# A change to a kernel

A Trainium2 kernel in raw Bass. Each change is traced through the code before it is run; then its result is given, and at the end why.

## The inputs

From the reference program:

~~~python
kernel_name = 'mk_audio_tower_d1_tok_audfeat512_r4_48f5ca'
~~~

The reference program's inputs, by name, type and shape:

~~~text
x: float32 [4, 32, 750]
L0_tok_W_ve: float32 [128, 32]
L0_tok_b_ve: float32 [128]
L0_tok_W_lin: float32 [128, 128]
L0_tok_b_lin: float32 [128]
L0_attn_basis: float32 [128, 128]
L0_attn_shared_q_w: float32 [128, 128]
L0_attn_shared_k_w: float32 [128, 128]
L0_attn_v_coeffs: float32 [128, 128]
L0_attn_o_coeffs: float32 [128, 128]
L0_attn_decay_logits: float32 [4]
L0_attn_out_scale: float32 []
L0_ffn_W1: float32 [128, 128]
L0_ffn_b1: float32 [128]
L0_ffn_W2: float32 [128, 128]
L0_ffn_b2: float32 [128]
~~~

## The kernel

This version passes the check below. Parts that the changes do not touch are left out, as marked.

~~~python
from contextlib import ExitStack
import concourse.bass as bass
from concourse import mybir
F32 = mybir.dt.float32
F32R = mybir.dt.float32r
ALU = mybir.AluOpType
ACT = mybir.ActivationFunctionType
B, CH, T = 4, 32, 750
D = 128
H, HD = 4, 32
C = 125
NC = T // C
W4 = B * C
STK = 3 * CH + 2
ALPHA = 0.1
EPS_LN = 1e-5
EPS_L2 = 1e-12
NBUF = 3
assert NC * C == T and B * CH == 128 and H * HD == D
def build(nc, x, W_ve, b_ve, W_lin, b_lin, basis, wq, wk, v_coeffs, o_coeffs, logits, out_scale,
          W1, b1, W2, b2, out):
    with ExitStack() as ctx:
        def sb(name, shape, dt=F32):
            return ctx.enter_context(nc.sbuf_tensor(name, shape, dt))
        def sem(name):
            return ctx.enter_context(nc.semaphore(name))
        IC = sb("ident_and_centring", [D, 2, D])
        ident, centre = IC[:, 0, :], IC[:, 1, :]
        block_mask = sb("block_mask", [D, H, HD])
        lo_rows = sb("lo_rows", [STK, 1])
        ones_blk = sb("ones_blk", [D, 2, B])
        w_lin = sb("w_lin", [D, D])
        ve_raw = sb("ve_raw", [D, CH + 1])
        VE = sb("ve_stack", [D, STK])
        BL = sb("b_lin_stack", [D, STK])
# ... lines 36 to 40 left out
        w_2 = sb("w_2", [D, D])
        b1_col = sb("b1_col", [D, 1])
        b2_row = sb("b2_row", [C, D])
        osc = sb("osc", [D, 1])
        b_lin_col = sb("b_lin_col", [D, 1])
        lin_T = sb("lin_T", [D, 2 * D])
        proj_T = sb("proj_T", [D, 3, STK])
        proj_rep = sb("proj_rep", [D, 3, B, CH])
        basis_ct = sb("basis_ct", [D, STK])
        tr4 = sb("tr4", [D, 4, D])
        w2_T = sb("w2_T", [D, D])
        o_T = sb("o_T", [D, D])
        w_hi = sb("w_hi", [STK, 4 * D], F32R)
        w_stk = sb("w_stk", [STK, 4 * D], F32R)
        Q0, K0, V0, H0 = 0, D, 2 * D, 3 * D
        gram = sb("gram", [D, 3, B, CH])
        gram_lin = sb("gram_lin", [D, 3])
        gram_c = sb("gram_c", [C, 3])
        lg_row = sb("lg_row", [C, H])
        lg_col = sb("lg_col", [D, 1])
        dec_row = sb("dec_row", [C, 3, H])
        dec_col = sb("dec_col", [D, 3])
        before = sb("before", [C, C])
# ... lines 64 to 66 left out
        qry_pow, chunk_pow = powers[:, C - 1::-1], powers[:, C:C + 1]
        table_in = sb("table_in", [D, 1])
        dmask = sb("dmask", [C, H, C])
        xt = sb("xt", [D, T])
        xd = sb("xd", [D, T])
        keep = sb("keep", [D, T])
        last10 = sb("last10", [D, 1])
        s_lr = sb("s_lr", [D, T])
        s_rl = sb("s_rl", [D, T])
        z = sb("z", [D, T])
        z_hi = sb("z_hi", [D, T], F32R)
        z_lo = sb("z_lo", [D, T], F32R)
        z_stk = sb("z_stk", [STK, NC, B, C], F32R)
        quad = sb("quad", [D, 3, T])
# ... lines 81 to 87 left out
        minus_half = sb("minus_half", [C, B])
# ... lines 89 to 93 left out
        qT = bufs("qT", [D, B, C])
        kT = [sb(f"kT{n}", [D, H, B, C]) for n in range(2)]
        q_dec = bufs("q_dec", [D, B, C])
        prob = [sb(f"prob{n}", [C, H, B, C]) for n in range(2)]
        rT = bufs("rT", [D, B, C])
        state = bufs("state", [D, B, D])
        state_m = bufs("state_m", [D, B, D])
        h2 = bufs("h2", [C, B, D])
        h2_b = bufs("h2_b", [C, B, D])
        bn6 = bufs("bn6", [C, B, 6])
        mv = bufs("mv", [C, B, 2])
        ve2 = bufs("ve2", [C, B])
        rstd2 = bufs("rstd2", [C, B])
# ... lines 107 to 110 left out
        kv_ps = ctx.enter_context(nc.psum_tensor("kv_ps", [128, 1024], F32))
        hx_ps, qr_ps, kf_ps, f2_ps, s0_ps, s1_ps = (
            ctx.enter_context(nc.psum_tensor(n, [128, 512], F32))
            for n in ("hx_ps", "qr_ps", "kf_ps", "f2_ps", "s0_ps", "s1_ps"))
        st_ps, at_ps = kv_ps[:, 0:512], kv_ps[:, 512:1024]
        sc_ps = [s0_ps, s1_ps]
        gram3 = at_ps[:, 0:3 * STK].rearrange("p (a b) -> p a b", a=3)
        x_in, lin_in, ve_in, bl_in, qk_in, bas_in, vo_in, f_in, row_in, dec_in = (
            sem(n) for n in ("x_in", "lin_in", "ve_in", "bl_in", "qk_in", "bas_in", "vo_in", "f_in",
                             "row_in", "dec_in"))
        pool_c, pool_pw, dv_c = sem("pool_c"), sem("pool_pw"), sem("dv_c")
        ident_ok, centre_ok, bl0_ok, lo_ok, mask_ok, tril_ok, ones_ok = (
            sem(n) for n in ("ident_ok", "centre_ok", "bl0_ok", "lo_ok", "mask_ok", "tril_ok", "ones_ok"))
        b1_in, osc_in, dec_u = sem("b1_in"), sem("osc_in"), sem("dec_u")
        one_ok, before_ok, table_ok, keypow_ps = (sem(n) for n in ("one_ok", "before_ok", "table_ok", "keypow_ps"))
        exp_ok, dec_ok, pow_ok, dmask_ok, keypow_ok, half_ok = (
            sem(n) for n in ("exp_ok", "dec_ok", "pow_ok", "dmask_ok", "keypow_ok", "half_ok"))
# ... lines 128 to 131 left out
        bct_ps, bct_ok, tr4_ps, tr4_ok, w2T_ps, w2T_ok, vo_ps, oT_ok = (
            sem(n) for n in ("bct_ps", "bct_ok", "tr4_ps", "tr4_ok", "w2T_ps", "w2T_ok", "vo_ps", "oT_ok"))
        rep_ok, kz_ok, whi_h, whi_qk, whi_v = (sem(n) for n in ("rep_ok", "kz_ok", "whi_h", "whi_qk", "whi_v"))
        whi_ok, wstk_ok = sem("whi_ok"), sem("wstk_ok")
        gram_ps, gramc_ps, gram_ok, gramc_ok = (
            sem(n) for n in ("gram_ps", "gramc_ps", "gram_ok", "gramc_ok"))
        z_ok, zhi_ok, zlo_ok, zstk_v, zstk_d, zstk_a, zone_ok = (
            sem(n) for n in ("z_ok", "zhi_ok", "zlo_ok", "zstk_v", "zstk_d", "zstk_a", "zone_ok"))
        quad_ps, quad_ok, ss_ps, ss_ok, pw_ok, scale_ok, stat_v = (
            sem(n) for n in ("quad_ps", "quad_ok", "ss_ps", "ss_ok", "pw_ok", "scale_ok", "stat_v"))
        (qkT_s, qT_ok, kT_ok, kv_s, kd_ok, vs_ok, h_s, h_ok, score_s, prob_ok, qd_ok, rT_s, rT_ok, st_s, st_ok,
         stm_ok, at_s, h2_ok, bn_ok, mv_ok, ve2_ok, rstd2_ok, xn_ok, xT_s, xT_ok, f1_s, gT_ok, h2b_ok, f2_s,
         y_ok) = (
            sem(n) for n in ("qkT_s", "qT_ok", "kT_ok", "kv_s", "kd_ok", "vs_ok", "h_s", "h_ok", "score_s",
                             "prob_ok", "qd_ok", "rT_s", "rT_ok", "st_s", "st_ok", "stm_ok", "at_s", "h2_ok",
                             "bn_ok", "mv_ok", "ve2_ok", "rstd2_ok", "xn_ok", "xT_s", "xT_ok", "f1_s", "gT_ok",
                             "h2b_ok", "f2_s", "y_ok"))
        out_ok = [sem(f"out_ok{n}") for n in range(NBUF)]
        HALF = T // 2
        HC = NC // 2
# ... lines 152 to 157 stand in the diff
            sp.dma_start(xt[:, :], x.rearrange("b c t -> (b c) t")).then_inc(x_in, 16)
            sp.dma_start(ve_raw[:, 0:CH], W_ve).then_inc(ve_in, 16)
            sp.dma_start(ve_raw[:, CH:CH + 1], b_ve.unsqueeze(1)).then_inc(ve_in, 16)
            sp.dma_start(wqk[:, 0:D], wq).then_inc(qk_in, 16)
            sp.dma_start(wqk[:, D:2 * D], wk).then_inc(qk_in, 16)
            sp.dma_start(w_basis[:, :], basis).then_inc(bas_in, 16)
            sp.dma_start(w_vc[:, :], v_coeffs).then_inc(vo_in, 16)
            sp.dma_start(w_oc[:, :], o_coeffs).then_inc(vo_in, 16)
            sp.dma_start(w_1[:, :], W1).then_inc(f_in, 16)
            sp.dma_start(w_2[:, :], W2).then_inc(f_in, 16)
            for part, src in enumerate((z_hi, z_lo, z_hi)):
                sp.wait_ge((zhi_ok, zlo_ok, zhi_ok)[part], 2)
                for b in range(B):
                    sp.dma_start(z_stk[part * CH:(part + 1) * CH, 0:NC - 1, b, :].bitcast(F32),
                                 src[CH * b:CH * b + CH, 0:(NC - 1) * C].bitcast(F32)
# ... lines 173 to 178 left out
            for part, b0 in enumerate((0, B // 2)):
                sp.wait_ge(y_ok, NC + part)
                sp.dma_start(out[b0:b0 + B // 2, 0:C, :].rearrange("b t f -> t b f"),
                             y[(NC - 1) % NBUF][:, b0:b0 + B // 2, :]).then_inc(out_ok[(NC - 1) % NBUF], 16)
            for n in range(NBUF):
                sp.wait_ge(out_ok[n], 16 * (NC // NBUF + (n == (NC - 1) % NBUF)))
        @block.gpsimd
        def _(pool):
            pool.memset(ident, 0.0).then_inc(pool_c, 1)
            pool.memset(BL[:, :], 0.0).then_inc(bl0_ok, 1)
            pool.wait_ge(pool_c, 1)
# ... lines 190 to 202 stand in the diff
                               pattern=[[-1, C]], channel_multiplier=1).then_inc(before_ok, 1)
            pool.memset(block_mask[:, :, :], 1.0).then_inc(pool_c, 1)
            pool.wait_ge(pool_c, 3)
            pool.affine_select(out=block_mask[:, :, :], in_=block_mask[:, :, :], compare_op=ALU.is_ge, fill=0.0,
                               base=0, pattern=[[-HD, H], [0, HD]], channel_multiplier=1).then_inc(pool_c, 1)
            pool.wait_ge(pool_c, 4)
# ... lines 209 to 257 stand in the diff
            act.dma_start(b_lin_col[:, 0:1], b_lin.unsqueeze(1)).then_inc(bl_in, 16)
            act.wait_ge(dv_c, 1)
            act.activation(table_in[:, :], xd[:, 0:1], ACT.Exp).then_inc(table_ok, 1)
            act.wait_ge(linT_ps, 1)
            act.activation(lin_T[:, :], kv_ps[:, 0:2 * D], ACT.Copy).then_inc(linT_ok, 1)
            act.wait_ge(projT_ps, 1)
            act.activation(proj_T[:, 0, :], hx_ps[:, 0:STK], ACT.Copy).then_inc(projT_ok, 1)
            act.wait_ge(hrep_ps, 1)
            act.activation(w_hi[:, H0:H0 + D], s1_ps[0:STK, 0:D], ACT.Copy).then_inc(whi_h, 1)
            act.wait_ge(qkrep_ps, 1)
            act.activation(w_hi[:, Q0:V0], qr_ps[0:STK, 0:2 * D], ACT.Copy).then_inc(whi_qk, 1)
            def q_out(i):
                act.wait_ge(qkT_s, 2 * i + 1)
                if i >= NBUF:
                    act.wait_ge(qd_ok, i - NBUF)
# ... lines 273 to 285 stand in the diff
            def h_out(i):
                act.wait_ge(h_s, i + 1)
                if i >= NBUF:
                    act.wait_ge(h2_ok, B * (i - NBUF + 1))
                act.activation(h_tok[i % NBUF][:, :, :].rearrange("p b f -> p (b f)"), hx_ps[0:C, :], ACT.Copy)\
                    .then_inc(h_ok, 1)
            def r_out(i):
                act.wait_ge(rT_s, i + 1)
                if i >= NBUF:
                    act.wait_ge(at_s, i - NBUF + 1)
                act.activation(rT[i % NBUF][:, :, :].rearrange("p b t -> p (b t)"), qr_ps[:, 0:W4], ACT.Copy)\
                    .then_inc(rT_ok, 1)
            def ffn_in(i, part=None):
                n, (ps, b0, b1) = i % NBUF, span(hx_ps, sc_ps[0], part)
                act.wait_ge(xT_s, i + 1 + (part or 0))
                if i >= NBUF:
                    act.wait_ge(f1_s, i - NBUF + 1)
                act.activation(xT[n][:, b0:b1, :].rearrange("p b t -> p (b t)"), ps[:, b0 * C:b1 * C], ACT.Copy)\
                    .then_inc(xT_ok, 1)
            def ffn_gelu(i, part=None):
                n, (ps, b0, b1) = i % NBUF, span(kf_ps, sc_ps[1], part)
                act.wait_ge(f1_s, i + 1 + (part or 0))
                if i == 0:
                    act.wait_ge(b1_in, 16)
                if i >= NBUF:
                    act.wait_ge(f2_s, i - NBUF + 1)
                act.activation(gT[n][:, b0:b1, :].rearrange("p b t -> p (b t)"), ps[:, b0 * C:b1 * C], ACT.Gelu,
                               bias=b1_col[:, 0:1]).then_inc(gT_ok, 1)
# ... lines 314 to 317 left out
            act.activation(basis_ct[:, :], f2_ps[:, 0:STK], ACT.Copy).then_inc(bct_ok, 1)
            act.wait_ge(zhi_ok, 1)
            for b in range(B):
                act.activation(z_stk[2 * CH:3 * CH, NC - 1, b, :],
                               z_hi[CH * b:CH * b + CH, (NC - 1) * C:T].bitcast(F32), ACT.Copy)\
                    .then_inc(zstk_a, 1)
            act.wait_ge(dec_in, 32)
# ... lines 325 to 342 stand in the diff
            q_out(1)
            k_out(1)
            for i in range(1, NC):
                h_out(i)
                ffn_in(i - 1)
                ffn_gelu(i - 1)
                r_out(i)
                if i < NC - 1:
                    q_out(i + 1)
                    k_out(i + 1)
# ... lines 353 to 355 left out
        @block.vector
        def _(dve):
            dve.memset(xd[:, 0:1], 0.0).then_inc(dv_c, 1)
            dve.memset(lo_rows[:, :], 0.0).then_inc(lo_ok, 1)
            dve.wait_ge(lo_ok, 1)
            dve.memset(lo_rows[2 * CH:3 * CH, :], -1.0).then_inc(lo_ok, 1)
            dve.memset(keep[:, :], 1.0 - ALPHA).then_inc(dv_c, 1)
# ... lines 363 to 370 stand in the diff
                              ALU.mult).then_inc(ve_ok, 1)
            dve.tensor_copy(VE[:, 3 * CH:STK], ve_raw[:, CH:CH + 1].broadcast_to([D, 2])).then_inc(ve_ok, 1)
# ... lines 373 to 380 stand in the diff
            dve.wait_ge(dv_c, 4)
            dve.tensor_tensor_scan(s_rl[:, ::-1], keep[:, :], xd[:, ::-1], last10[:, 0:1], ALU.mult,
# ... lines 383 to 394 stand in the diff
                for b in range(B):
                    dve.tensor_copy(z_stk[part * CH:(part + 1) * CH, NC - 1, b, :],
                                    src[CH * b:CH * b + CH, (NC - 1) * C:T].bitcast(F32)).then_inc(zstk_v, 1)
            def stack_w(ps, c0, c1, hi_ok):
                dve.wait_ge(hi_ok, 1)
                dve.scalar_tensor_tensor(out=w_stk[:, c0:c1], in0=w_hi[:, c0:c1].bitcast(F32),
                                         scalar=lo_rows[:, 0:1], in1=ps, op0=ALU.mult, op1=ALU.add)\
                    .then_inc(wstk_ok, 1)
            dve.wait_ge(lo_ok, 3)
            stack_w(qr_ps[0:STK, 0:2 * D], Q0, V0, whi_qk)
            stack_w(s1_ps[0:STK, 0:D], H0, H0 + D, whi_h)
            dve.wait_ge(qkT_ps, 1)
            dve.tensor_copy(proj_T[:, 1:3, :].rearrange("p a b -> p (a b)"), at_ps[:, 0:2 * STK])\
# ... lines 408 to 410 left out
            dve.tensor_copy(proj_rep[:, :, :, :], proj_T[:, :, 0:CH].unsqueeze(2).broadcast_to([D, 3, B, CH]))\
                .then_inc(rep_ok, 1)
            dve.wait_ge(exp_ok, 2)
            dve.tensor_scalar(dec_row[:, 1, :], dec_row[:, 0, :], 1.0, None, ALU.add).then_inc(dec_u, 1)
            dve.tensor_scalar(dec_col[:, 1:2], dec_col[:, 0:1], 1.0, None, ALU.add).then_inc(dec_u, 1)
            dve.wait_ge(dec_u, 2)
            dve.reciprocal(dec_row[:, 2, :], dec_row[:, 1, :]).then_inc(dec_ok, 1)
            dve.reciprocal(dec_col[:, 2:3], dec_col[:, 1:2]).then_inc(dec_ok, 1)
            dve.wait_ge(dec_ok, 2)
            dve.wait_ge(before_ok, 1)
            dve.wait_ge(one_ok, 2)
            for h in range(H):
                ins = dve.tensor_tensor_scan(dmask[:, h, ::-1], dec_row[:, 2, h:h + 1].broadcast_to([C, C]),
                                             before[:, ::-1], 0.0, ALU.mult, ALU.add)
# ... lines 425 to 431 stand in the diff
            for a in range(3):
                dve.tensor_tensor(gram[:, a, :, :], gram3[:, a, 0:CH].unsqueeze(1).broadcast_to([D, B, CH]),
                                  block_mask[:, :, :], ALU.mult).then_inc(gram_ok, 1)
            dve.tensor_scalar(gram_lin[:, :], gram3[:, :, 3 * CH], 2.0, None, ALU.mult).then_inc(gram_ok, 1)
            dve.tensor_scalar(gram_c[:, 0:1], at_ps[0:C, 3 * STK:3 * STK + 1], 1.0 / D, EPS_LN, ALU.mult, ALU.add)\
                .then_inc(gram_ok, 1)
            dve.tensor_copy(gram_c[:, 1:3], at_ps[0:C, 3 * STK + 1:3 * STK + 3]).then_inc(gram_ok, 1)
            def quads(half):
                first = 3 * (1 - half)
                for a in range(3):
                    dve.wait_ge(quad_ps, first + a + 1)
                    dve.scalar_tensor_tensor(out=quad[:, a, half * HALF:(half + 1) * HALF],
                                             in0=quad_bank[half][a][:, 0:HALF], scalar=gram_lin[:, a:a + 1],
                                             in1=z[:, half * HALF:(half + 1) * HALF], op0=ALU.add,
                                             op1=ALU.mult).then_inc(quad_ok, 1)
            def sums(half):
                dve.wait_ge(ss_ps, 2 - half)
                for a in range(3):
                    at = (half * 3 + a) * HC * B
                    dve.tensor_scalar(ss[:, a, half, :], hx_ps[0:C, at:at + HC * B], gram_c[:, a:a + 1],
                                      EPS_LN if a == 0 else 0.0, ALU.add, ALU.max).then_inc(ss_ok, 1)
            def scales(half):
# ... lines 454 to 457 left out
                rb = rstd[:, half, :].unsqueeze(1).broadcast_to([C, 2, HC * B])
                dve.tensor_tensor(nrm2[:, :, half, :], nrm[:, 1:3, half, :], rb, ALU.mult).then_inc(stat_v, 1)
# ... lines 460 to 465 left out
                dve.tensor_tensor(sc_qk[:, :, half, :], rec[:, :, half, :], rb, ALU.mult).then_inc(stat_v, 1)
                dve.wait_ge(stat_v, k + 5)
                dve.tensor_tensor(sc_v[:, half, :], sc_qk[:, 1, half, :], rstd[:, half, :], ALU.mult)\
                    .then_inc(scale_ok, 1)
            kv = kv_ps[0:C, :].rearrange("p (b f) -> p b f", b=B)
            def probs(i, h):
                if h == 0 and i == 0:
                    dve.wait_ge(dmask_ok, 1)
                if h == 0 and i >= 2:
                    dve.wait_ge(rT_s, i - 1)
                dve.wait_ge(score_s, H * i + h + 1)
                dve.tensor_tensor(prob[i % 2][:, h, :, :],
                                  sc_ps[h % 2][0:C, 0:W4].rearrange("p (b t) -> p b t", b=B),
                                  dmask[:, h, :].unsqueeze(1).broadcast_to([C, B, C]), ALU.mult)\
                    .then_inc(prob_ok, 1)
            def keys(i):
                n = i % NBUF
                dve.wait_ge(kv_s, 2 * i + 2)
                if i == 0:
                    dve.wait_ge(keypow_ok, 1)
                if i >= NBUF:
                    dve.wait_ge(st_s, i - NBUF + 1)
                dve.tensor_tensor(k_dec[n][:, :, :], kv[:, :, 0:D],
                                  key_pow[:, :].unsqueeze(1).broadcast_to([C, B, D]), ALU.mult).then_inc(kd_ok, 1)
            def values(i):
# ... lines 491 to 493 left out
                if i >= NBUF:
                    dve.wait_ge(rT_s, i - NBUF + 1)
                dve.tensor_tensor(v_sc[n][:, :, :], kv[:, :, D:2 * D],
                                  sc_v[:, c // HC, (c % HC) * B:(c % HC) * B + B].unsqueeze(2)
                                  .broadcast_to([C, B, D]), ALU.mult).then_inc(vs_ok, 1)
            def carry_on(i):
                dve.wait_ge(st_s, i + 1)
                new = state[i % NBUF][:, :, :].rearrange("p b f -> p (b f)")
                if i >= NBUF:
                    dve.wait_ge(stm_ok, i - NBUF + 1)
                if i == 0:
                    dve.tensor_copy(new, st_ps).then_inc(st_ok, 1)
                else:
                    dve.wait_ge(st_ok, i)
                    dve.wait_ge(pow_ok, 1)
                    dve.scalar_tensor_tensor(
                        out=new, in0=state[(i - 1) % NBUF][:, :, :].rearrange("p b f -> p (b f)"),
                        scalar=chunk_pow, in1=st_ps, op0=ALU.mult, op1=ALU.add).then_inc(st_ok, 1)
# ... lines 512 to 578 stand in the diff
        def _(pe):
            pe.wait_ge(lin_in, 16)
            pe.wait_ge(centre_ok, 1)
            pe.matmul(kv_ps[:, 0:2 * D], w_lin[:, :], IC[:, :, :].rearrange("p a b -> p (a b)"),
                      start=True, stop=True).then_inc(linT_ps, 1)
            pe.wait_ge(linT_ok, 1)
            pe.wait_ge(ve_ok, 2)
            pe.wait_ge(bl0_ok, 2)
            pe.matmul(hx_ps[:, 0:STK], lin_T[:, D:2 * D], VE[:, :], start=True, stop=False)
            pe.matmul(hx_ps[:, 0:STK], centre, BL[:, :], start=False, stop=True).then_inc(projT_ps, 1)
            pe.matmul(s1_ps[0:STK, 0:D], VE[:, :], lin_T[:, 0:D], start=True, stop=False)
            pe.matmul(s1_ps[0:STK, 0:D], BL[:, :], ident, start=False, stop=True).then_inc(hrep_ps, 1)
            pe.wait_ge(projT_ok, 1)
            pe.wait_ge(qk_in, 32)
            pe.matmul(qr_ps[0:STK, 0:2 * D], proj_T[:, 0, :], wqk[:, :], start=True, stop=True)\
                .then_inc(qkrep_ps, 1)
            pe.wait_ge(bas_in, 16)
            pe.matmul(f2_ps[:, 0:STK], w_basis[:, :], proj_T[:, 0, :], start=True, stop=True)\
                .then_inc(bct_ps, 1)
            pe.matmul(at_ps[:, 0:STK], wqk[:, 0:D], proj_T[:, 0, :], start=True, stop=True)
            pe.matmul(at_ps[:, STK:2 * STK], wqk[:, D:2 * D], proj_T[:, 0, :], start=True, stop=True)\
                .then_inc(qkT_ps, 1)
            def forms():
                pe.wait_ge(rep_ok, 1)
                for a in range(3):
                    pe.matmul(at_ps[:, a * STK:(a + 1) * STK], proj_rep[:, a, :, :].rearrange("p b c -> p (b c)"),
                              proj_T[:, a, :], start=True, stop=True)
                for a in range(3):
                    ins = pe.matmul(at_ps[0:C, 3 * STK + a:3 * STK + a + 1],
                                    proj_T[:, a, 3 * CH:3 * CH + 1].broadcast_to([D, C]),
                                    proj_T[:, a, 3 * CH:3 * CH + 1], start=True, stop=True)
                ins.then_inc(gram_ps, 1)
            def quads(half):
                if half == 1:
                    pe.wait_ge(gram_ok, 6)
                    pe.wait_ge(qT_ok, 1)
                    pe.wait_ge(kT_ok, H)
# ... lines 616 to 622 left out
            def sums(half):
                if half == 1:
                    pe.wait_ge(ones_ok, 2)
                    pe.wait_ge(h_ok, 1)
                else:
                    pe.wait_ge(ss_ok, 3)
                for a in range(3):
                    pe.wait_ge(quad_ok, 3 * (1 - half) + a + 1)
                    for c in range(HC):
                        at = ((half * 3 + a) * HC + c) * B
                        first = half * HALF + c * C
                        ins = pe.matmul(hx_ps[0:C, at:at + B], quad[:, a, first:first + C],
                                        ones_blk[:, min(a, 1), :], start=True, stop=True)
                ins.then_inc(ss_ps, 1)
            def project_q(i):
                if i > 0:
                    pe.wait_ge(rT_ok, i)
                pe.matmul(qr_ps[:, 0:W4], w_stk[:, Q0:Q0 + D],
                          z_stk[:, NC - 1 - i, :, :].rearrange("p b t -> p (b t)"),
                          start=True, stop=True).then_inc(qkT_s, 1)
            def project_k(i):
                if i > 1:
                    pe.wait_ge(gT_ok, i - 1)
                pe.matmul(kf_ps[:, 0:W4], w_stk[:, K0:K0 + D],
                          z_stk[:, NC - 1 - i, :, :].rearrange("p b t -> p (b t)"),
                          start=True, stop=True).then_inc(qkT_s, 1)
            def project_kv(i):
# ... lines 650 to 655 stand in the diff
                for b in range(B):
                    if b == 2 and i == 0:
                        pe.wait_ge(gram_ok, 6)
                    if b == 2 and i > 0:
                        pe.wait_ge(h2_ok, B * i)
                    ins = pe.matmul(kv_ps[0:C, b * 2 * D:(b + 1) * 2 * D], z_stk[:, c, b, :],
                                    w_stk[:, K0:K0 + 2 * D], start=True, stop=True)
                    if b % 2:
                        ins.then_inc(kv_s, 1)
            def project_h(i):
                c = NC - 1 - i
                if i == 1:
                    pe.wait_ge(ss_ok, 6)
                if i > 1:
                    pe.wait_ge(xT_ok, i - 1)
                for b in range(B):
                    ins = pe.matmul(hx_ps[0:C, b * D:(b + 1) * D], z_stk[:, c, b, :],
                                    w_stk[:, H0:H0 + D], start=True, stop=True)
                ins.then_inc(h_s, 1)
# ... lines 675 to 682 stand in the diff
                for b in range(B):
                    ins = pe.matmul(sc_ps[h % 2][0:C, b * C:(b + 1) * C], kT[i % 2][:, h, b, :],
                                    qT[i % NBUF][:, b, :], start=True, stop=True)
                ins.then_inc(score_s, 1)
            def recall(i):
                pe.wait_ge(qd_ok, i)
                pe.wait_ge(stm_ok, i)
                for b in range(B):
                    pe.matmul(qr_ps[:, b * C:(b + 1) * C], state_m[(i - 1) % NBUF][:, b, :],
                              q_dec[i % NBUF][:, b, :], start=(b == 0), stop=False, skip_group_check=True)
            def retrieve(i):
                n = i % NBUF
                pe.wait_ge(vs_ok, i + 1)
                for b in range(B):
                    if b == 0:
                        pe.wait_ge(prob_ok, H * (i + 1))
                    for h in range(H):
                        cols = slice(h * HD, (h + 1) * HD)
                        ins = pe.matmul(qr_ps[cols, b * C:(b + 1) * C], v_sc[n][:, b, cols],
                                        prob[i % 2][:, h, b, :], start=(i == 0 and b == 0),
                                        stop=(b == B - 1), skip_group_check=True)
                ins.then_inc(rT_s, 1)
            def carry(i):
                n = i % NBUF
                pe.wait_ge(kd_ok, i + 1)
                pe.wait_ge(vs_ok, i + 1)
                for b in range(B):
                    ins = pe.matmul(st_ps[:, b * D:(b + 1) * D], k_dec[n][:, b, :], v_sc[n][:, b, :],
                                    start=True, stop=True)
                ins.then_inc(st_s, 1)
            def attention_out(i):
                n = i % NBUF
                pe.wait_ge(rT_ok, i + 1)
# ... lines 716 to 722 stand in the diff
                for b in range(b0, b1):
                    pe.wait_ge(xn_ok, B * i + b + 1)
                    ins = pe.transpose(ps[:, b * C:(b + 1) * C], xn[n][:, b, :], ident[0:C, 0:C])
                ins.then_inc(xT_s, 1)
            def ffn_1(i, part=None):
                n, (ps, b0, b1) = i % NBUF, span(kf_ps, sc_ps[1], part)
                pe.wait_ge(xT_ok, i + 1 + (part or 0))
                pe.matmul(ps[:, b0 * C:b1 * C], tr4[:, 3, :], xT[n][:, b0:b1, :].rearrange("p b t -> p (b t)"),
                          start=True, stop=True).then_inc(f1_s, 1)
            def ffn_2(i, part=None):
                n, (ps, b0, b1) = i % NBUF, span(f2_ps, qr_ps, part)
                pe.wait_ge(gT_ok, i + 1 + (part or 0))
                if i > 0:
                    pe.wait_ge(y_ok, i)
                for b in range(b0, b1):
# ... lines 738 to 777 stand in the diff
            for i in range(1, NC):
# ... lines 779 to 789 stand in the diff
                    carry(i)
                    project_q(i + 1)
                ffn_2(i - 1)
                if i < NC - 1:
                    project_k(i + 1)
                attention_out(i)
            for part in range(2):
                ffn_turn(NC - 1, part)
            for part in range(2):
                ffn_1(NC - 1, part)
            for part in range(2):
                ffn_2(NC - 1, part)
# ... lines 802 to 804 left out
def kernel(**inputs):
# ... lines 806 to 817 left out
    args.append(nc.dram_tensor("out_dram", (B, T, D), _mybir.dt.from_np(_np.dtype("float32")),
# ... lines 819 to 822 left out
~~~

## The check

Each version is built for the chip and then run in the instruction-level simulator with its race detector on. The run must end, and the outputs must be finite and agree with the reference within bounds. A version can fail by a data race, a semaphore race, a deadlock, NaN or inf, wrong values, a read of memory that it has not written, or a refusal by the build. The simulator fills memory that was never written with NaN and refuses most reads of bytes that still belong to an earlier tile.

## Change 1, to the kernel above

~~~diff
--- before.py
+++ after.py
@@ -152,6 +152,8 @@
         quad_bank = {1: [qr_ps, kf_ps, f2_ps], 0: [kf_ps, f2_ps, s0_ps]}
         def span(whole, other, part):
             return (whole, 0, B) if part is None else ((whole, other)[part], part * B // 2, (part + 1) * B // 2)
+        def batches(part):
+            return (0, B) if part is None else (part * B // 2, (part + 1) * B // 2)
         block = ctx.enter_context(nc.Block())
         @block.sync
         def _(sp):
@@ -190,13 +192,12 @@
             pool.affine_select(out=ident, in_=ident, compare_op=ALU.not_equal, fill=1.0, base=0,
                                pattern=[[-1, D]], channel_multiplier=1).then_inc(ident_ok, 1)
             pool.wait_ge(ident_ok, 1)
-            pool.tensor_scalar(centre, ident, -1.0 / D, None, ALU.add).then_inc(centre_ok, 1)
+            pool.memset(z_stk[3 * CH:STK, NC - 1, :, :].bitcast(F32), 1.0).then_inc(zone_ok, 1)
             pool.dma_start(lg_row[:, :], logits.unsqueeze(0).broadcast_to([C, H])).then_inc(dec_in, 16)
             pool.dma_start(lg_col[:, :], logits.unsqueeze(1).unsqueeze(2).broadcast_to([H, HD, 1]))\
                 .then_inc(dec_in, 16)
-            pool.dma_start(osc[:, :], out_scale.unsqueeze(0).broadcast_to([D, 1])).then_inc(osc_in, 16)
-            pool.dma_start(b1_col[:, :], b1.unsqueeze(1)).then_inc(b1_in, 16)
-            pool.dma_start(b2_row[:, :], b2.unsqueeze(0).broadcast_to([C, D])).then_inc(row_in, 16)
+            pool.wait_ge(zone_ok, 1)
+            pool.memset(kT[0][:, :, :, :], 0.0).then_inc(kz_ok, 1)
             pool.memset(before[:, :], 0.0).then_inc(pool_c, 1)
             pool.wait_ge(pool_c, 2)
             pool.affine_select(out=before[:, :], in_=before[:, :], compare_op=ALU.not_equal, fill=1.0, base=-1,
@@ -209,49 +210,63 @@
             pool.affine_select(out=block_mask[:, :, :], in_=block_mask[:, :, :], compare_op=ALU.is_ge, fill=0.0,
                                base=HD - 1, pattern=[[HD, H], [0, HD]], channel_multiplier=-1)\
                 .then_inc(mask_ok, 1)
+            pool.dma_start(osc[:, :], out_scale.unsqueeze(0).broadcast_to([D, 1])).then_inc(osc_in, 16)
+            pool.dma_start(b1_col[:, :], b1.unsqueeze(1)).then_inc(b1_in, 16)
             pool.wait_ge(f_in, 32)
             for w in (w_1, w_2):
                 pool.affine_select(out=w[:, :], in_=w[:, :], compare_op=ALU.is_ge, fill=0.0, base=0,
                                    pattern=[[-1, D]], channel_multiplier=1).then_inc(tril_ok, 1)
-            pool.wait_ge(tril_ok, 2)
-            pool.memset(z_stk[3 * CH:STK, :, :, :].bitcast(F32), 1.0).then_inc(zone_ok, 1)
-            pool.wait_ge(zone_ok, 1)
-            pool.memset(kT[0][:, :, :, :], 0.0).then_inc(kz_ok, 1)
+            pool.dma_start(b2_row[:, :], b2.unsqueeze(0).broadcast_to([C, D])).then_inc(row_in, 16)
             pool.wait_ge(mask_ok, 1)
             pool.tensor_copy(ones_blk[:, 1, :], block_mask[:, :, 0]).then_inc(ones_ok, 1)
             pool.tensor_scalar(ones_blk[:, 0, :], block_mask[:, :, 0], 1.0 / D, None, ALU.mult)\
                 .then_inc(ones_ok, 1)
             pool.memset(minus_half[:, :], -0.5).then_inc(half_ok, 1)
+            pool.wait_ge(ones_ok, 2)
+            pool.wait_ge(half_ok, 1)
+            pool.memset(z_stk[3 * CH:STK, 0:NC - 1, :, :].bitcast(F32), 1.0).then_inc(zone_ok, 1)
+            pool.wait_ge(zone_ok, 2)
             pool.memset(kT[1][:, :, :, :], 0.0).then_inc(kz_ok, 1)
-            for i in range(NC):
+            def distance(i):
                 n = i % NBUF
-                if i > 0:
-                    pool.wait_ge(qT_ok, i + 1)
-                    pool.wait_ge(pow_ok, 1)
-                    if i > NBUF:
-                        pool.wait_ge(rT_s, i - NBUF + 1)
-                    pool.tensor_tensor(q_dec[n][:, :, :], qT[n][:, :, :],
-                                       qry_pow.unsqueeze(1).broadcast_to([D, B, C]),
-                                       ALU.mult).then_inc(qd_ok, 1)
-                if i < NC - 1:
-                    pool.wait_ge(st_ok, i + 1)
-                    if i >= NBUF:
-                        pool.wait_ge(rT_s, i - NBUF + 2)
-                    pool.tensor_tensor(state_m[n][:, :, :], state[n][:, :, :],
-                                       block_mask[:, :, :].rearrange("p h d -> p (h d)").unsqueeze(1)
-                                       .broadcast_to([D, B, D]), ALU.mult).then_inc(stm_ok, 1)
-                pool.wait_ge(mv_ok, B * (i + 1))
-                pool.tensor_scalar(ve2[n][:, :], mv[n][:, :, 1], EPS_LN, None, ALU.add).then_inc(ve2_ok, 1)
-                pool.wait_ge(ve2_ok, i + 1)
-                pool.wait_ge(half_ok, 1)
-                pool.tensor_tensor(rstd2[n][:, :], ve2[n][:, :], minus_half[:, :], ALU.pow)\
+                pool.wait_ge(qT_ok, i + 1)
+                pool.wait_ge(pow_ok, 1)
+                if i > NBUF:
+                    pool.wait_ge(rT_s, i - NBUF + 1)
+                pool.tensor_tensor(q_dec[n][:, :, :], qT[n][:, :, :],
+                                   qry_pow.unsqueeze(1).broadcast_to([D, B, C]), ALU.mult).then_inc(qd_ok, 1)
+            def mask_state(i):
+                n = i % NBUF
+                pool.wait_ge(st_ok, i + 1)
+                if i >= NBUF:
+                    pool.wait_ge(rT_s, i - NBUF + 2)
+                pool.tensor_tensor(state_m[n][:, :, :], state[n][:, :, :],
+                                   block_mask[:, :, :].rearrange("p h d -> p (h d)").unsqueeze(1)
+                                   .broadcast_to([D, B, D]), ALU.mult).then_inc(stm_ok, 1)
+            def rsqrt(i, part=None):
+                n, (b0, b1) = i % NBUF, batches(part)
+                pool.wait_ge(mv_ok, B * i + b1)
+                pool.tensor_scalar(ve2[n][:, b0:b1], mv[n][:, b0:b1, 1], EPS_LN, None, ALU.add).then_inc(ve2_ok, 1)
+                pool.wait_ge(ve2_ok, i + 1 + (part or 0))
+                pool.tensor_tensor(rstd2[n][:, b0:b1], ve2[n][:, b0:b1], minus_half[:, b0:b1], ALU.pow)\
                     .then_inc(rstd2_ok, 1)
+            def add_b2(i, part=None):
+                n, (b0, b1) = i % NBUF, batches(part)
                 pool.wait_ge(row_in, 16)
                 if i >= NBUF:
                     pool.wait_ge(y_ok, i - NBUF + 1)
-                pool.tensor_tensor(h2_b[n][:, :, :], h2[n][:, :, :],
-                                   b2_row[:, :].unsqueeze(1).broadcast_to([C, B, D]), ALU.add)\
+                pool.tensor_tensor(h2_b[n][:, b0:b1, :], h2[n][:, b0:b1, :],
+                                   b2_row[:, :].unsqueeze(1).broadcast_to([C, b1 - b0, D]), ALU.add)\
                     .then_inc(h2b_ok, 1)
+            for i in range(NC - 1):
+                mask_state(i)
+                distance(i + 1)
+                rsqrt(i)
+                add_b2(i)
+            for part in range(2):
+                rsqrt(NC - 1, part)
+            for part in range(2):
+                add_b2(NC - 1, part)
         @block.scalar
         def _(act):
             act.dma_start(w_lin[:, :], W_lin).then_inc(lin_in, 16)
@@ -273,13 +288,13 @@
                     act.wait_ge(score_s, H * (i - NBUF + 1))
                 act.activation(qT[i % NBUF][:, :, :].rearrange("p b t -> p (b t)"), qr_ps[:, 0:W4], ACT.Copy)\
                     .then_inc(qT_ok, 1)
-            def k_out(i):
+            def k_out(i, heads=range(H)):
                 act.wait_ge(qkT_s, 2 * i + 2)
                 if i < 2:
                     act.wait_ge(kz_ok, i + 1)
                 else:
                     act.wait_ge(score_s, H * (i - 1))
-                for h in range(H):
+                for h in heads:
                     rows = slice(h * HD, (h + 1) * HD)
                     act.activation(kT[i % 2][rows, h, :, :].rearrange("p b t -> p (b t)"), kf_ps[rows, 0:W4],
                                    ACT.Copy).then_inc(kT_ok, 1)
@@ -325,18 +340,19 @@
             act.activation(dec_row[:, 0, :], lg_row[:, :], ACT.Exp, scale=-1.0).then_inc(exp_ok, 1)
             act.activation(dec_col[:, 0:1], lg_col[:, :], ACT.Exp, scale=-1.0).then_inc(exp_ok, 1)
             q_out(0)
+            k_out(0, range(0, H // 2))
             act.wait_ge(tr4_ps, 1)
-            act.activation(tr4[:, :, :].rearrange("p a b -> p (a b)"), s0_ps[:, :], ACT.Copy)\
+            act.activation(tr4[:, :, :].rearrange("p a b -> p (a b)"), st_ps, ACT.Copy)\
                 .then_inc(tr4_ok, 1)
             act.wait_ge(vo_ps, 1)
             act.activation(w_hi[:, V0:H0], f2_ps[0:STK, 0:D], ACT.Copy).then_inc(whi_v, 1)
-            k_out(0)
             h_out(0)
             act.wait_ge(vo_ps, 2)
             act.wait_ge(osc_in, 16)
             act.activation(o_T[:, :], kv_ps[:, 0:D], ACT.Copy, scale=osc[:, 0:1]).then_inc(oT_ok, 1)
             act.wait_ge(w2T_ps, 1)
-            act.activation(w2_T[:, :], s0_ps[:, 0:D], ACT.Copy).then_inc(w2T_ok, 1)
+            act.activation(w2_T[:, :], kv_ps[:, D:2 * D], ACT.Copy).then_inc(w2T_ok, 1)
+            k_out(0, range(H // 2, H))
             roots(1)
             r_out(0)
             roots(0)
@@ -363,8 +379,11 @@
             dve.memset(first_one[:, 1:C + 1], 0.0).then_inc(one_ok, 1)
             dve.memset(first_one[:, 0:1], 1.0).then_inc(one_ok, 1)
             dve.wait_ge(ident_ok, 1)
+            dve.tensor_scalar(centre, ident, -1.0 / D, None, ALU.add).then_inc(centre_ok, 1)
             dve.tensor_scalar(lo_rows[3 * CH:STK, :], ident[3 * CH:STK, STK - 1:STK], -1.0, None, ALU.mult)\
                 .then_inc(lo_ok, 1)
+            dve.wait_ge(x_in, 16)
+            dve.tensor_tensor(xd[:, 1:T], xt[:, 1:T], xt[:, 0:T - 1], ALU.subtract).then_inc(dv_c, 1)
             dve.wait_ge(ve_in, 32)
             dve.tensor_scalar(VE[:, 0:3 * CH].rearrange("p (a c) -> p a c", a=3),
                               ve_raw[:, 0:CH].unsqueeze(1).broadcast_to([D, 3, CH]), 0.5 * ALPHA, None,
@@ -373,8 +392,6 @@
             dve.wait_ge(bl_in, 16)
             dve.wait_ge(bl0_ok, 1)
             dve.tensor_copy(BL[:, 3 * CH:STK], b_lin_col[:, 0:1].broadcast_to([D, 2])).then_inc(bl0_ok, 1)
-            dve.wait_ge(x_in, 16)
-            dve.tensor_tensor(xd[:, 1:T], xt[:, 1:T], xt[:, 0:T - 1], ALU.subtract).then_inc(dv_c, 1)
             dve.wait_ge(dv_c, 3)
             dve.tensor_scalar(last10[:, :], xd[:, T - 1:T], 1.0 / ALPHA, None, ALU.mult).then_inc(dv_c, 1)
             dve.tensor_tensor_scan(s_lr[:, :], keep[:, :], xd[:, :], 0.0, ALU.mult, ALU.add).then_inc(dv_c, 1)
@@ -383,12 +400,12 @@
                                    ALU.add).then_inc(dv_c, 1)
             dve.wait_ge(dv_c, 6)
             def split_z(t0, t1, k):
-                dve.tensor_tensor(z[:, t0:t1], s_lr[:, t0:t1], s_rl[:, t0:t1], ALU.add).then_inc(z_ok, 1)
                 dve.wait_ge(z_ok, k)
                 dve.tensor_copy(z_hi[:, t0:t1], z[:, t0:t1]).then_inc(zhi_ok, 1)
                 dve.wait_ge(zhi_ok, k)
                 dve.tensor_tensor(z_lo[:, t0:t1], z[:, t0:t1], z_hi[:, t0:t1].bitcast(F32), ALU.subtract)\
                     .then_inc(zlo_ok, 1)
+            dve.tensor_tensor(z[:, T - C:T], s_lr[:, T - C:T], s_rl[:, T - C:T], ALU.add).then_inc(z_ok, 1)
             split_z(T - C, T, 1)
             for part, src in ((0, z_hi), (1, z_lo)):
                 dve.wait_ge((zhi_ok, zlo_ok)[part], 1)
@@ -425,7 +442,7 @@
             ins.then_inc(dmask_ok, 1)
             dve.tensor_tensor_scan(powers[:, :], dec_col[:, 2:3].broadcast_to([D, C + 1]), first_one[:, :],
                                    0.0, ALU.mult, ALU.add).then_inc(pow_ok, 1)
-            split_z(0, T - C, 2)
+            dve.tensor_tensor(z[:, 0:T - C], s_lr[:, 0:T - C], s_rl[:, 0:T - C], ALU.add).then_inc(z_ok, 1)
             stack_w(f2_ps[0:STK, 0:D], V0, H0, whi_v)
             dve.wait_ge(gram_ps, 1)
             dve.wait_ge(mask_ok, 1)
@@ -512,67 +529,76 @@
             def last_sum(i, part=None):
                 n, (ps, b0, b1) = i % NBUF, span(f2_ps, qr_ps, part)
                 dve.wait_ge(f2_s, i + 1 + (part or 0))
-                dve.wait_ge(h2b_ok, i + 1)
+                dve.wait_ge(h2b_ok, i + 1 + (part or 0))
                 if i >= NBUF:
                     dve.wait_ge(out_ok[n], 16 * (i // NBUF))
                 dve.tensor_tensor(y[n][:, b0:b1, :], ps[0:C, b0 * D:b1 * D].rearrange("p (b f) -> p b f", f=D),
                                   h2_b[n][:, b0:b1, :], ALU.add).then_inc(y_ok, 1)
-            def residual(i):
-                n, c = i % NBUF, NC - 1 - i
-                dve.wait_ge(at_s, i + 1)
+            def residual(i, part=None):
+                n, c, (b0, b1) = i % NBUF, NC - 1 - i, batches(part)
+                dve.wait_ge(at_s, i + 1 + (part or 0))
                 dve.wait_ge(h_ok, i + 1)
                 if i >= NBUF:
                     dve.wait_ge(h2b_ok, i - NBUF + 1)
-                for b in range(B):
+                for b in range(b0, b1):
                     at = (c % HC) * B + b
                     dve.scalar_tensor_tensor(out=h2[n][:, b, :], in0=at_ps[0:C, b * D:(b + 1) * D],
                                              scalar=sc_qk[:, 0, c // HC, at:at + 1],
                                              in1=h_tok[n][:, b, :], op0=ALU.mult, op1=ALU.add)\
                         .then_inc(h2_ok, 1)
-                for b in range(B):
+            def statistics(i, part=None):
+                n, (b0, b1) = i % NBUF, batches(part)
+                for b in range(b0, b1):
                     dve.wait_ge(h2_ok, B * i + b + 1)
                     dve.bn_stats(bn6[n][:, b, :], h2[n][:, b, :]).then_inc(bn_ok, 1)
-                for b in range(B):
+                for b in range(b0, b1):
                     dve.wait_ge(bn_ok, B * i + b + 1)
                     dve.bn_aggr(mv[n][:, b, :], bn6[n][:, b, :]).then_inc(mv_ok, 1)
-            def normed(i):
-                n = i % NBUF
-                dve.wait_ge(rstd2_ok, i + 1)
+            def normed(i, part=None):
+                n, (b0, b1) = i % NBUF, batches(part)
+                dve.wait_ge(rstd2_ok, i + 1 + (part or 0))
                 if i >= NBUF:
                     dve.wait_ge(xT_s, i - NBUF + 1)
-                for b in range(B):
+                for b in range(b0, b1):
                     dve.tensor_scalar(xn[n][:, b, :], h2[n][:, b, :], mv[n][:, b, 0:1], rstd2[n][:, b:b + 1],
                                       ALU.subtract, ALU.mult).then_inc(xn_ok, 1)
             probs(0, 0)
             probs(0, 1)
             dve.wait_ge(keypow_ps, 1)
             dve.tensor_copy(key_pow[:, :], f2_ps[0:C, 0:D]).then_inc(keypow_ok, 1)
+            split_z(0, T - C, 2)
             quads(1)
-            keys(0)
             probs(0, 2)
             sums(1)
             probs(0, 3)
+            keys(0)
             scales(1)
             values(0)
             quads(0)
+            sums(0)
             carry_on(0)
-            sums(0)
             residual(0)
             scales(0)
             for i in range(1, NC):
                 probs(i, 0)
+                statistics(i - 1)
                 probs(i, 1)
+                probs(i, 2)
                 normed(i - 1)
                 if i < NC - 1:
                     keys(i)
                 values(i)
-                probs(i, 2)
                 probs(i, 3)
                 if i < NC - 1:
                     carry_on(i)
                 last_sum(i - 1)
-                residual(i)
-            normed(NC - 1)
+                if i < NC - 1:
+                    residual(i)
+            for part in range(2):
+                residual(NC - 1, part)
+                statistics(NC - 1, part)
+            for part in range(2):
+                normed(NC - 1, part)
             for part in range(2):
                 last_sum(NC - 1, part)
         @block.tensor
@@ -650,6 +676,7 @@
                 c = NC - 1 - i
                 if i == 0:
                     pe.wait_ge(oT_ok, 1)
+                    pe.wait_ge(w2T_ok, 1)
                     pe.wait_ge(wstk_ok, 3)
                 else:
                     pe.wait_ge(st_ok, i)
@@ -675,8 +702,6 @@
             def score(i, h):
                 if h == 0:
                     pe.wait_ge(qT_ok, i + 1)
-                    if i == 0:
-                        pe.wait_ge(w2T_ok, 1)
                 pe.wait_ge(kT_ok, H * i + h + 1)
                 if H * i + h >= 2:
                     pe.wait_ge(prob_ok, H * i + h - 1)
@@ -716,7 +741,8 @@
                 for b in range(B):
                     ins = pe.matmul(at_ps[0:C, b * D:(b + 1) * D], rT[n][:, b, :], o_T[:, :],
                                     start=True, stop=True)
-                ins.then_inc(at_s, 1)
+                    if b == B - 1 or (i == NC - 1 and b == B // 2 - 1):
+                        ins.then_inc(at_s, 1)
             def ffn_turn(i, part=None):
                 n, (ps, b0, b1) = i % NBUF, span(hx_ps, sc_ps[0], part)
                 pe.wait_ge(h_ok, min(i + 2, NC))
@@ -738,40 +764,42 @@
                     ins = pe.matmul(ps[0:C, b * D:(b + 1) * D], gT[n][:, b, :], w2_T[:, :],
                                     start=True, stop=True)
                 ins.then_inc(f2_s, 1)
-            pe.wait_ge(wstk_ok, 2)
+            pe.wait_ge(wstk_ok, 1)
             pe.wait_ge(zone_ok, 1)
             pe.wait_ge(zstk_v, 2 * B)
             pe.wait_ge(zstk_a, B)
             project_q(0)
             project_k(0)
+            pe.wait_ge(wstk_ok, 2)
             project_h(0)
             pe.wait_ge(vo_in, 32)
             pe.wait_ge(tril_ok, 2)
             for j, w in enumerate((w_vc, w_oc, w_basis, w_1)):
-                ins = pe.transpose(s0_ps[:, j * D:(j + 1) * D], w[:, :], ident)
+                ins = pe.transpose(st_ps[:, j * D:(j + 1) * D], w[:, :], ident)
             ins.then_inc(tr4_ps, 1)
             forms()
+            score(0, 0)
             pe.wait_ge(tr4_ok, 1)
             pe.wait_ge(bct_ok, 1)
             pe.matmul(f2_ps[0:STK, 0:D], basis_ct[:, :], tr4[:, 0, :], start=True, stop=True)\
                 .then_inc(vo_ps, 1)
             pe.matmul(kv_ps[:, 0:D], tr4[:, 1, :], tr4[:, 2, :], start=True, stop=True).then_inc(vo_ps, 1)
-            pe.transpose(s0_ps[:, 0:D], w_2[:, :], ident).then_inc(w2T_ps, 1)
-            score(0, 0)
+            pe.transpose(kv_ps[:, D:2 * D], w_2[:, :], ident).then_inc(w2T_ps, 1)
             score(0, 1)
             pe.wait_ge(pow_ok, 1)
             pe.wait_ge(wstk_ok, 3)
             pe.transpose(f2_ps[0:C, 0:D], powers[:, 0:C], ident).then_inc(keypow_ps, 1)
             project_kv(0)
             quads(1)
-            sums(1)
             score(0, 2)
             score(0, 3)
-            retrieve(0)
+            sums(1)
             quads(0)
             carry(0)
+            retrieve(0)
+            sums(0)
             attention_out(0)
-            sums(0)
+            pe.wait_ge(zone_ok, 2)
             pe.wait_ge(zstk_d, 16 * 3 * B)
             project_q(1)
             project_k(1)
@@ -779,11 +807,11 @@
                 project_h(i)
                 score(i, 0)
                 score(i, 1)
+                project_kv(i)
                 score(i, 2)
-                project_kv(i)
                 score(i, 3)
+                recall(i)
                 ffn_turn(i - 1)
-                recall(i)
                 ffn_1(i - 1)
                 retrieve(i)
                 if i < NC - 1:
~~~

### Trace

1. Hunks in order.
 - `batches(part)` is added, giving batch ranges.
 - Pool: `centre` leaves. The `z_stk` ones rows become two memsets (`zone_ok` 1, 2). The `kT[0]` clear moves early, and the `osc`, `b1`, `b2` DMAs move later. The per-chunk loop becomes `distance`, `mask_state`, `rsqrt`, `add_b2`, with the last chunk in halves.
 - ACT: `k_out(0)` is split into heads 0-1 and 2-3. `tr4` is read from `st_ps`, and `w2_T` from `kv_ps[:, D:2 * D]`.
 - DVE prologue: `centre` arrives, `xd` moves earlier, and the `z` add leaves `split_z`.
 - DVE chunks: `residual` and `statistics` are separated and the last chunk halved. The orders of `keys`, `sums`, `probs` and `split_z` change.
 - PE: `w2T_ok` moves from `score` to `project_kv`. `at_s` gets an extra increment inside the last `attention_out`. The four transposes go to `st_ps`, and the `w_2` transpose to `kv_ps[:, D:2 * D]`. `score`, `sums`, `retrieve`, `quads`, `carry` and `recall` are reordered.

2. Is `centre` written before use? DVE waits `ident_ok` 1, writes it and increments `centre_ok`. PE waits `centre_ok` 1 before reading both planes of `IC`. The `ident` plane is covered through DVE's own wait. Closed.

3. Do the DVE counts still hold? `dv_c`: `xd[:, 0:1]` 1, `keep` 2, `xd[:, 1:T]` 3, `last10` 4, scans 5 and 6. The waits for 3, 4 and 6 are in place. `z_ok` is 1 for the tail and 2 for the rest. `split_z(0, T - C, 2)` waits 2 before the copy and `zhi_ok` 2 before the subtraction. DVE's `quads(1)` comes after it. The second `z` add precedes the gram operations on a FIFO engine, ahead of the `gram_ok` 6 that PE waits on. Closed.

4. Do the ones rows exist in time? Chunk `NC - 1` is written with `zone_ok` 1, which PE awaits before `project_q(0)`. Chunks 0 to 4 are written with `zone_ok` 2, awaited before `project_q(1)`. `kT[0]` is cleared with `kz_ok` 1 before `k_out(0, range(0, 2))`, and `kT[1]` with 2. The later copies for heads 2 and 3 follow on ACT, so `kT_ok` still counts 1 to 4. Closed.

5. Does PE start too early with `wstk_ok` 1? The first `stack_w` covers `Q0` to `V0`, columns 0 to 255, which hold the Q and K weights. `project_h(0)` waits 2. `score(0, 0)` writes untouched `s0_ps`; `score(0, 1)` writes `s1_ps` after `wstk_ok` 2 covers DVE's read. Closed.

6. The new home of `tr4`: `st_ps` is `kv_ps[:, 0:512]`, one 2 KiB bank. Its earlier content was read by ACT before `linT_ok`, which PE awaited. ACT reads `st_ps` and gives `tr4_ok`, awaited before `kv_ps[:, 0:D]` is written. `forms()` meanwhile writes `at_ps`, the other bank. Closed.

7. The new home of `w2_T`. PE issues:
 `pe.matmul(kv_ps[:, 0:D], ...).then_inc(vo_ps, 1)`
 `pe.transpose(kv_ps[:, D:2 * D], w_2[:, :], ident).then_inc(w2T_ps, 1)`
 ACT issues `act.wait_ge(vo_ps, 2)`, then reads `kv_ps[:, 0:D]` into `o_T`, and only afterwards `act.wait_ge(w2T_ps, 1)`. Is the transpose ordered with the `o_T` read? Columns 0-127 and 128-255 are disjoint, but both lie in bank 0 and all four quadrants. At `vo_ps` 2 the transpose may be in flight. PE has no wait on `oT_ok` until `project_kv(0)`, and ACT's other wait is on `osc_in`. Nothing orders the pair. The Trainium skill's PSUM page says a TensorE write and a ScalarE read in one bank and quadrant collide even at disjoint columns. Before the change the transpose went to `s0_ps`, another bank. ACT may well arrive late, after the `w_hi` and `h_out(0)` copies, so actual overlap depends on timing; the missing order does not.

8. `project_kv(0)` waits `oT_ok` 1 and `w2T_ok` 1, so the bank is free before KV lands there. Closed.

9. Prologue PE: `score(0, 2)`, `score(0, 3)`, `sums(1)`, `quads(0)`, `carry(0)`, `retrieve(0)`. `quads(0)` with `a` = 2 writes `s0_ps`, which `probs(0, 2)` reads. Formerly `retrieve(0)` came first with `prob_ok` 4. Now the printed waits before it reach only `prob_ok` 2 (from `score(0, 3)`) and `quad_ok` 3, whose increments precede `probs(0, 2)` on DVE. The interior waits of PE's `quads(0)` are left out, so this stays open and carries no weight.

10. Can the prologue hang? DVE runs `quads(1)`, `probs(0, 2)`, `sums(1)`, `probs(0, 3)`, `keys(0)`, `scales(1)`, `values(0)`, `quads(0)`, `sums(0)`. PE supplies `quad_ps` 1-3, `score_s` 3-4, `ss_ps` 1, `quad_ps` 4-6, then carry and retrieve once `vs_ok` is 1, then `ss_ps` 2. Each comes before the DVE operation that PE needs next. No cycle in the printed lines.

11. Middle trip, i = 3. PE's `project_kv(3)` waits `st_ok` 3 and `h2_ok` 12, both from DVE's previous trip. `score(3, 2)` waits `prob_ok` 13. `probs(3, 2)` waits `score_s` 15, from `score(3, 2)`, which PE issues after that KV projection. `recall(3)` waits `qd_ok` 3 and `stm_ok` 3, which Pool gives by `mask_state(2)` and `distance(3)` before `rsqrt(2)`. `statistics(2)` brings `mv_ok` to 12, `rsqrt(2)` follows, then `normed(2)`. `recall` starts the `qr_ps` group and `ffn_turn` and `ffn_1` use `hx_ps` and `kf_ps`, so the group survives until `retrieve(3)`. Closed.

12. Last trip, i = 5. `rsqrt` waits `mv_ok` 22 and 24 and `ve2_ok` 6 and 7. `normed` waits `rstd2_ok` 6 and 7, and `last_sum` waits `h2b_ok` 6 and 7. Each producer adds one per half after 5 earlier ones. Counts close.

13. The last `attention_out`: `if b == B - 1 or (i == NC - 1 and b == B // 2 - 1): ins.then_inc(at_s, 1)`. After b = 1, `at_s` is 6; PE goes straight on to b = 2 and 3, writing columns 256-511 of `at_ps`. DVE's `residual(5, 0)` waits `at_s` 6 and reads `at_ps[0:C, 0:128]`, then 128-255. Does anything hold PE or DVE apart? `h_ok` 6 and `h2b_ok` 3 are earlier events, and the PE loop has no wait between b = 1 and b = 2. `at_ps` is one bank, and the outputs and reads share all quadrants through partition 124. This is a PE write against a VectorE read of one bank, and here the two are started back to back, so overlap is likely in time as well. Elsewhere the halves use two banks through `span`; this split uses only one.

14. Weighing: counts, initialisation and progress hold where printed. Two bank pairs lack ordering: `o_T` read against the `w_2` transpose, met first, and the half-way `at_s` read against PE's remaining writes, the likelier to overlap in time. Their bytes are disjoint, so a detector looking only at bytes would let them pass; the check counts bank conflicts as races. The forecast is a data race through a PSUM bank conflict.

Verdict before the run: it fails with a data race (chance of passing: 32 in 100).

### Result

The version failed with a data race.

~~~text
PsumBankConflict: PSUM bank conflict (core 0): Activation READ(kv_ps) and the earlier PE WRITE(kv_ps) both use PSUM bank 0, partitions 0-31, and nothing orders them: the earlier instruction is PE instruction #32 and engine Activation is only synchronized with PE instructions through #31.
Prior Instruction I-852 :  PE Matmult out=[dt.float32@kv_ps_set+128:[[1024, 128], [1, 128]]] in=[dt.float32@ident_and_centring_set:[[256, 128], [1, 128]], dt.float32@w_2_set:[[128, 128], [1, 128]]] start_tensor_calc=True stop_tensor_calc=True is_transpose=True tile_size=(128, 128) tile_position=(0, 0)  update:S[w2T_ps]++1
Current Instruction I-246 : ACT Activation wait:S[osc_in]>=16 out=[dt.float32@o_T_set:[[128, 128], [1, 128]]] in=[dt.float32@kv_ps_set:[[1024, 128], [1, 128]], 0, dt.float32@osc_set:[[1, 128], [1, 1]], 0] func=ActivationFunctionType.Copy  update:S[oT_ok]++1
~~~

## Trying a fix

Step 7: `vo_ps` 2 covers PE through #31; transpose #32 still writes bank 0 while I-246 reads it for `o_T`. `w2T_ps` 1 must precede that read. Step 13's half-way `at_s` lacks a second bank; step 9's `s0_ps` write likely needs `prob_ok` 3.

~~~diff
--- before.py
+++ after.py
@@ -349,7 +349,7 @@
             h_out(0)
             act.wait_ge(vo_ps, 2)
+            act.wait_ge(w2T_ps, 1)
             act.wait_ge(osc_in, 16)
             act.activation(o_T[:, :], kv_ps[:, 0:D], ACT.Copy, scale=osc[:, 0:1]).then_inc(oT_ok, 1)
-            act.wait_ge(w2T_ps, 1)
             act.activation(w2_T[:, :], kv_ps[:, D:2 * D], ACT.Copy).then_inc(w2T_ok, 1)
             k_out(0, range(H // 2, H))
@@ -543,5 +543,6 @@
                 for b in range(b0, b1):
                     at = (c % HC) * B + b
-                    dve.scalar_tensor_tensor(out=h2[n][:, b, :], in0=at_ps[0:C, b * D:(b + 1) * D],
+                    ps = st_ps if part else at_ps
+                    dve.scalar_tensor_tensor(out=h2[n][:, b, :], in0=ps[0:C, b * D:(b + 1) * D],
                                              scalar=sc_qk[:, 0, c // HC, at:at + 1],
                                              in1=h_tok[n][:, b, :], op0=ALU.mult, op1=ALU.add)\
@@ -740,5 +741,6 @@
                 pe.wait_ge(rT_ok, i + 1)
                 for b in range(B):
-                    ins = pe.matmul(at_ps[0:C, b * D:(b + 1) * D], rT[n][:, b, :], o_T[:, :],
+                    ps = st_ps if i == NC - 1 and b >= B // 2 else at_ps
+                    ins = pe.matmul(ps[0:C, b * D:(b + 1) * D], rT[n][:, b, :], o_T[:, :],
                                     start=True, stop=True)
                     if b == B - 1 or (i == NC - 1 and b == B // 2 - 1):
@@ -795,4 +797,5 @@
             score(0, 3)
             sums(1)
+            pe.wait_ge(prob_ok, 3)
             quads(0)
             carry(0)
~~~

`w2T_ps` orders both ACT reads after the transpose. The last output half uses bank 0, free once `retrieve(5)` has awaited `vs_ok` 6, while DVE reads bank 1. `prob_ok` 3 needs only `score(0, 2)`, already issued, so no cycle appears. No increment changes. The remaining risk is another order broken by the reshuffle behind left-out waits; a pass is likelier than not. Chance of passing: 82 in 100.

The patched version passed the check.

The pass confirms that `w2T_ps` 1 before the `o_T` copy removes the reported conflict; the patched version was not run on a chip. It is a cure, and gives up the overlap of that copy with the transpose. The half-way `at_s` stays, now with two banks, but no run tested that hunk alone. `prob_ok` 3 rests on a guess at left-out waits and may be more order than needed.

## Why change 1 failed

The deciding rule, given by the message and by the Trainium skill's PSUM page, is that a TensorE write and another engine's access to one bank and quadrant must be ordered whatever their columns. Before the change the transpose's place in `s0_ps`, another bank, protected the pair.

A chip would be exposed too, whenever the accesses overlap in time: the skill measured `PSUM_COLLISION`, with colliding reads mostly returning wrong data.

The trace in hindsight. The forecast was right. Step 7 decided it.

Step 13's fault was never shown by a message: the failing run stopped earlier, and the patched version places batches 2 and 3 of the last chunk in `st_ps`. The printed lines alone bear it out.

Step 9 stays open. The patched version adds a wait for `prob_ok` 3 before PE's `quads(0)`, so its pass does not tell whether the left-out waits were enough. The same pass supports the counts and the progress of steps 10 to 12. One sentence of step 12 is false for `mv_ok`: `statistics` adds one per batch, so two per half after 20 earlier ones, which still gives the 22 and 24 that `rsqrt` awaits. The message bears out step 14: the check counts a bank conflict as a race.

To carry over. When a result is moved into free columns of a PSUM bank, or one semaphore increment is split so that a reader starts half-way through a bank, check that any two accesses to that bank and quadrant by different engines, reads included, are ordered by a wait or a chain of waits, whatever columns they touch. A wait for the write of a reader's own columns is not enough while another TensorE write there may be in flight.
